# A change to a kernel

A Trainium2 kernel in raw Bass. Each change is traced through the code before it is run; then its result is given, and at the end why.

## The inputs

From the reference program:

~~~python
kernel_name = 'mk_prb_d1_jaxref_r8_3d8673'
~~~

The reference program's inputs, by name, type and shape:

~~~text
L0_attn_x: float32 [2, 1024, 256]
L0_attn_qkv_w: float32 [16, 48]
L0_attn_conv_w0: float32 [8, 1, 3, 3]
L0_attn_conv_b0: float32 [8]
L0_attn_conv_w1: float32 [8, 1, 3, 3]
L0_attn_conv_b1: float32 [8]
L0_attn_proj_w: float32 [16, 16]
L0_attn_proj_b: float32 [16]
L0_attn_ln_w: float32 [16]
L0_attn_ln_b: float32 [16]
L0_ffn_gate_weight: float32 [16, 256]
L0_ffn_e_score_correction_bias: float32 [16]
L0_ffn_gate_proj: float32 [16, 176, 256]
L0_ffn_up_proj: float32 [16, 176, 256]
L0_ffn_down_proj: float32 [16, 256, 176]
L0_ffn_shared_gate_w: float32 [352, 256]
L0_ffn_shared_up_w: float32 [352, 256]
L0_ffn_shared_down_w: float32 [256, 352]
~~~

## The kernel

This version passes the check below. Parts that the changes do not touch are left out, as marked.

~~~python
from contextlib import ExitStack
import concourse.bass as bass
from concourse import mybir
F32 = mybir.dt.float32
F32R = mybir.dt.float32r
ALU = mybir.AluOpType
ACT = mybir.ActivationFunctionType
AX = mybir.AxisListType
P = 128
B = 2
ROWS = 1024
H = 256
KT = H // P
T = B * ROWS
C = 16
TOK = H // C
WIN = 8
HD = C // 2
NE = 16
TOP = 6
I = 176
SI = 2 * I
NBLK = 4
BT = T // NBLK
TILES = BT // P
SHARED = -(-SI // P)
# ... lines 27 to 29 left out
WTILE = UP + H
SLOTS = 8
RAW = 3
LN_EPS = 1e-5
GROUPS = [(0, 3), (3, 6), (9, 6), (15, 6), (21, 4)]
COMBO = 3 * HD * P
C_QKV, C_PROJ, C_GATE = 0, 3 * C, 4 * C
C_ROW = C_GATE + KT * NE
R_BIAS, R_LNW, R_LNB, R_PB, R_CW, R_CB = 0, NE, NE + C, NE + 2 * C, NE + 3 * C, NE + 3 * C + 6 * HD
CONSTS = C_ROW + R_CB + 2 * HD
def first_unit(g):
    return sum(n for _, n in GROUPS[:g]) * NBLK
# ... lines 42 to 50 left out
class Tally:
    def __init__(self):
        self.n, self.it, self.per = 0, None, 0
    def add(self, k=1):
# ... lines 55 to 59 left out
        self.it, self.per, self.start = it, per, self.n
# ... lines 61 to 63 left out
        self.it = None
def segments(tile):
    row = (tile - SHARED) * P
    e = row // I
    cut = min(P, (e + 1) * I - row)
# ... lines 69 to 71 left out
def build(nc, x, wall, consts, out):
    ctx = ExitStack()
    with ctx:
        def sb(name, shape, dt=F32):
            return ctx.enter_context(nc.sbuf_tensor(name, shape, dt))
        def sem(name):
            return ctx.enter_context(nc.semaphore(name))
        comb_dram = nc.dram_tensor("comb_dram", [NE, T], F32).ap()
        xn_dram = nc.dram_tensor("xn_dram", [P, TOK * H], F32).ap()
        xpix = sb("xpix", [P, TOK * H])
        yacc = sb("yacc", [P, TOK * H])
        xT_hi = sb("xT_hi", [P, KT, T], F32R)
        xT_lo = sb("xT_lo", [P, KT, T], F32R)
        qkv = sb("qkv", [P, 2 * B * COMBO])
        w_hi = sb("w_hi", [P, SLOTS, WTILE], F32R)
        w_lo = sb("w_lo", [P, SLOTS, WTILE], F32R)
        raw = sb("raw", [P, RAW, WTILE])
# ... lines 89 to 93 left out
        prod = sb("prod", [P, 2, HD * P])
        cst = sb("cst", [P, CONSTS])
        ident = sb("ident", [P, P])
        mask8 = sb("mask8", [P, WIN])
        blk_hi = sb("blk_hi", [P, 3 * C * WIN], F32R)
        blk_lo = sb("blk_lo", [P, 3 * C * WIN], F32R)
        pblk = sb("pblk", [P, P])
        prow = sb("prow", [1, P])
        ones = sb("ones", [1, P])
        gw2 = sb("gw2", [P, KT, 2 * NE], F32R)
        combT = sb("combT", [P, 2, P])
        stats = sb("stats", [P, TOK, 6])
        mv = sb("mv", [P, TOK, 2])
        rstd = sb("rstd", [P, TOK])
        expo = sb("expo", [P, P])
        mx = sb("mx", [P, 2, P])
        guA = [ctx.enter_context(nc.psum_tensor(f"gate{i}", [P, BT], F32)) for i in range(2)]
        guB = [ctx.enter_context(nc.psum_tensor(f"up{i}", [P, BT], F32)) for i in range(2)]
        ps_y = ctx.enter_context(nc.psum_tensor("ps_y", [P, TILES * H], F32))
        misc = [ctx.enter_context(nc.psum_tensor(f"misc{i}", [P, 512], F32)) for i in range(2)]
        x_in = [sem(f"x_in{i}") for i in range(4)]
        cst_in, yacc_in, xn_out, comb_out = sem("cst_in"), sem("yacc_in"), sem("xn_out"), sem("comb_out")
        xn_in, out_done = sem("xn_in"), sem("out_done")
# ... lines 117 to 123 stand in the diff
        wsplit_hi, wsplit_lo = sem("wsplit_hi"), sem("wsplit_lo")
        g_ps, u_ps, sil_ok, t_ok, m_ok, ihi_ok, ilo_ok = (
            sem("g_ps"), sem("u_ps"), sem("sil_ok"), sem("t_ok"), sem("m_ok"), sem("ihi_ok"), sem("ilo_ok"))
        d_ok, y_ps, y_ok = sem("d_ok"), sem("y_ps"), sem("y_ok")
        step, sub_ok, exp_ok, att_ok, attx_ok = sem("step"), sem("sub_ok"), sem("exp_ok"), sem("att_ok"), sem("attx_ok")
        at_ps, at_sb, z_ps, z_sb = sem("at_ps"), sem("at_sb"), sem("z_ps"), sem("z_sb")
# ... lines 130 to 145 stand in the diff
            def load_raw(m):
                if m >= RAW:
                    sp.wait_ge(wsplit_hi, m - RAW + 1)
                    sp.wait_ge(wsplit_lo, m - RAW + 1)
                sp.dma_start(raw[:, m % RAW, :], wall[m]).then_inc(raw_in[m % RAW], 16)
            for q in range(4):
                sp.dma_start(xpix[:, q * 1024:(q + 1) * 1024], x_pix[:, q * 1024:(q + 1) * 1024]).then_inc(x_in[q], 16)
                if q == 0:
                    sp.dma_start(cst[:, :], consts).then_inc(cst_in, 16)
            for m in range(RAW):
# ... lines 156 to 166 stand in the diff
            sp.wait_ge(comb_out, 16)
            for g in range(1, 5):
                m0, n = GROUPS[g]
                r0 = first_unit(g) - first_unit(1)
                def comb_block(b, last, slots_new):
                    for i in range(n):
                        if not (slots_new and i < 2):
                            sp.wait_ge(t_ok, r0 + n * b + i - 1)
                        for p0, p1, e in segments(m0 + i):
                            sp.dma_start(comb[p0:p1, i % 2, :],
                                         comb_dram[e:e + 1, bass.ds(b * BT, BT)].to_broadcast([p1 - p0, BT])
                                         ).then_inc(comb_in[i % 2], 16)
                        if last and g < 4 and i < GROUPS[g + 1][1]:
                            load_raw(m0 + n + i)
                comb_block(0, False, g == 1)
                with sp.Fori(1, NBLK - 1) as b:
                    comb_block(b, False, False)
# ... lines 184 to 197 stand in the diff
            nc.gpsimd.memset(mask8[:, :], 1.0).then_inc(gen, 1)
            nc.gpsimd.memset(ones[:, :], 1.0).then_inc(masks, 1)
            nc.gpsimd.memset(expo[:, :], -0.5).then_inc(gen, 1)
            pool.wait_ge(gen, 3)
            nc.gpsimd.affine_select(out=ident[:, :], in_=ident[:, :], compare_op=ALU.not_equal, fill=1.0, base=0,
                                    pattern=[[-1, P]], channel_multiplier=1).then_inc(masks, 1)
            nc.gpsimd.affine_select(out=mask8[:, :], in_=mask8[:, :], compare_op=ALU.is_ge, fill=0.0, base=0,
                                    pattern=[[-C, WIN]], channel_multiplier=1).then_inc(gen, 1)
            pool.wait_ge(gen, 4)
            nc.gpsimd.affine_select(out=mask8[:, :], in_=mask8[:, :], compare_op=ALU.is_ge, fill=0.0, base=C - 1,
                                    pattern=[[C, WIN]], channel_multiplier=-1).then_inc(masks, 1)
            for q in range(4):
# ... lines 210 to 215 stand in the diff
                nc.gpsimd.tensor_tensor(w_lo[:, s, :], raw[:, m % RAW, :], w_hi[:, s, :].bitcast(F32), ALU.subtract
                                        ).then_inc(wsplit_lo, 1)
            def lo(u, par):
                pool.wait_ge(ihi_ok, u + 1)
                nc.gpsimd.tensor_tensor(in_lo[:, par, :], inter[:, par, :], in_hi[:, par, :].bitcast(F32), ALU.subtract
                                        ).then_inc(ilo_ok, 1)
            for m in range(RAW):
# ... lines 223 to 228 left out
            for g in range(1, 5):
                m0, n = GROUPS[g]
                U0 = first_unit(g)
                def unit_block(b, last):
                    for i in range(n):
# ... lines 234 to 237 left out
                        nc.gpsimd.tensor_tensor(sil[:, i % 2, :], sil[:, i % 2, :], comb[:, i % 2, :], ALU.mult
                                                ).then_inc(t_ok, 1)
                        lo(u - 1, (i + 1) % 2)
                        if last and g < 4 and i < GROUPS[g + 1][1]:
                            split_lo(m0 + n + i)
                with pool.Fori(0, NBLK - 1) as b:
                    unit_block(b, False)
                unit_block(NBLK - 1, True)
# ... lines 246 to 250 left out
        def _(act):
            def split_hi(m):
                act.wait_ge(raw_in[m % RAW], 16 * (m // RAW + 1))
                if m >= SLOTS:
                    act.wait_ge(d_ok, last_unit(m - SLOTS) + 1)
                nc.scalar.activation(w_hi[:, m % SLOTS, :], raw[:, m % RAW, :], ACT.Copy).then_inc(wsplit_hi, 1)
# ... lines 257 to 287 stand in the diff
                    act.wait_ge(m_ok, u - 1)
                nc.scalar.activation(sil[:, par, :], guA[par][:, :], ACT.Silu).then_inc(sil_ok, 1)
            def hi(u, par, early):
                act.wait_ge(m_ok, u + 1)
                if not early:
                    act.wait_ge(d_ok, u - 1)
                nc.scalar.activation(in_hi[:, par, :], inter[:, par, :], ACT.Copy).then_inc(ihi_ok, 1)
            for u in range(first_unit(1)):
# ... lines 296 to 302 stand in the diff
                for m in early_splits(u):
                    split_hi(m)
            for g in range(1, 5):
                m0, n = GROUPS[g]
                U0 = first_unit(g)
                def unit_block(b, last, extra):
                    for i in range(n):
# ... lines 310 to 312 left out
                        if last and g < 4 and i < GROUPS[g + 1][1]:
                            split_hi(m0 + n + i)
                        if g == 2 and i == 1:
                            act.wait_ge(sub_ok, b + 1)
                            sc = xpix[:, bass.ds(b * 1024, 1024)]
                            nc.scalar.activation(sc, sc, ACT.Exp, scale=HD ** -0.5).then_inc(exp_ok, 1)
                        if extra:
                            extra(n * b + i)
                if g < 4:
                    with act.Fori(0, NBLK - 1) as b:
                        unit_block(b, False, None)
                    unit_block(NBLK - 1, True, None)
                else:
                    def tail_step(s):
                        if s == 0:
                            act.wait_ge(att_ok, 4)
                            for cb in range(4):
                                bt, br = divmod(cb, 2)
                                src = qkv[:, cb * COMBO:cb * COMBO + HD * P]
                                dst = xpix[:, bt * 2048:(bt + 1) * 2048].rearrange(
                                    "p (i j r d) -> p r d i j", i=WIN, j=16, r=2)[:, br]
                                if br == 0:
                                    src = src.rearrange("p (d i j) -> p d i j", d=HD, i=WIN)
                                else:
                                    src = src.rearrange("p (d j i) -> p d i j", d=HD, i=WIN)
                                nc.scalar.activation(dst, src, ACT.Copy).then_inc(attx_ok, 1)
# ... lines 339 to 348 stand in the diff
                    for b in range(NBLK):
                        unit_block(b, b == NBLK - 1, tail_step)
            hi(first_unit(5) - 1, 1, False)
            for hf in range(2):
                act.wait_ge(zc_ok, hf + 1)
                nc.scalar.activation(xpix[:, hf * 2048:(hf + 1) * 2048], Z[:, hf * 2048:(hf + 1) * 2048], ACT.Square
                                     ).then_inc(sq_ok, 1)
        @block.tensor
        def _(pe):
# ... lines 358 to 372 stand in the diff
                        last = nc.tensor.matmul(ps_y[:, c * 32:c * 32 + 32], xs[:, k, c * P:(c + 1) * P], gw2[:, k, :],
# ... lines 374 to 389 stand in the diff
                pe.wait_ge(wsplit_lo, tile + 1)
                s = tile % SLOTS
                for a, (ps, done) in enumerate(((guA[par], g_ps), (guB[par], u_ps))):
                    for k in range(KT):
                        w0 = (a * KT + k) * P
                        for q, (ws, xs) in enumerate(((w_hi, xT_hi), (w_hi, xT_lo), (w_lo, xT_hi))):
                            last = nc.tensor.matmul(ps[:, :], ws[:, s, w0:w0 + P], xs[:, k, bass.ds(b * BT, BT)],
                                                    start=(k == 0 and q == 0), stop=(k == KT - 1 and q == 2))
                    last.then_inc(done, 1)
            def down(tile, u, par, first, final, blocks_before):
# ... lines 400 to 402 left out
                s = tile % SLOTS
                for t in range(TILES):
                    for q, (xs, ws) in enumerate(((in_hi, w_hi), (in_hi, w_lo), (in_lo, w_hi))):
                        last = nc.tensor.matmul(ps_y[:, t * H:(t + 1) * H], xs[:, par, t * P:(t + 1) * P],
                                                ws[:, s, UP:WTILE], start=(first and q == 0 and t % 2 == 0),
                                                stop=(final and q == 2), skip_group_check=True)
                return last
# ... lines 410 to 412 left out
            for g in range(5):
                m0, n = GROUPS[g]
                U0 = first_unit(g)
                def body(b, last_block, extra):
                    for i in range(n):
                        u = U0 + n * b + i
                        if i + 2 < n:
                            gate_up(m0 + i + 2, b, u + 2, (U0 + i) % 2 if n % 2 == 0 else (u % 2), False)
                        elif not last_block:
# ... lines 422 to 427 stand in the diff
                        last.then_inc(d_ok, 1)
# ... lines 429 to 434 stand in the diff
                        for h in range(2):
                            last = nc.tensor.transpose(misc[0][:, h * P:(h + 1) * P], prod[:, 1, h * P:(h + 1) * P], ident[:, :])
                        last.then_inc(combT_ok, 1)
                def tail_step(s):
                    for j in transposes_at(s):
                        bt, i = divmod(j, WIN)
                        pe.wait_ge(attx_ok, 4)
                        if j >= 2:
                            pe.wait_ge(at_sb, j - 1)
                        for h in range(2):
                            a0 = bt * 2048 + i * 256 + h * P
                            last = nc.tensor.transpose(misc[j % 2][:, h * P:(h + 1) * P], xpix[:, a0:a0 + P], ident[:, :])
                        last.then_inc(at_ps, 1)
                    for j in projections_at(s):
                        pe.wait_ge(at_sb, 16)
                        if j >= 2:
                            pe.wait_ge(z_sb, j - 1)
                        first = True
# ... lines 453 to 459 stand in the diff
                                first = False
                        last.then_inc(z_ps, 1)
                if g in (0, 4):
                    for b in range(NBLK):
                        body(b, b == NBLK - 1, combine_step if g == 0 else tail_step)
                else:
                    with pe.Fori(0, NBLK - 1) as b:
                        body(b, False, None)
                    body(NBLK - 1, True, None)
        @block.vector
        def _(dve):
            mine = Tally()
            def do(ins):
                ins.then_inc(step, 1)
                mine.add()
            def settle():
                dve.wait_ge(step, mine.value())
# ... lines 477 to 483 stand in the diff
                for j in range(4 * q, 4 * q + 4):
                    settle()
# ... lines 486 to 492 stand in the diff
               cst[:, C_QKV:C_QKV + 3 * C].unsqueeze(2).to_broadcast([P, 3 * C, WIN]),
# ... lines 494 to 527 stand in the diff
                return area(a, 256).rearrange("p (c e) -> p c e", e=NE)
            LOG, SC, SFC, SEL, COMB = 0, 256, 512, 768, 1024
            PAIR, GS, GR, SUM = 1280, 1280 + 384, 1280 + 448, 1280 + 512
            dve.wait_ge(logit_ok, 1)
            lg = ps_y[:, 0:512].rearrange("p (c h e) -> p h c e", h=2, e=NE)
# ... lines 533 to 580 stand in the diff
                    dve.wait_ge(t_ok, u + 1 - first_unit(1))
                else:
                    dve.wait_ge(sil_ok, u + 1)
                if not early:
                    dve.wait_ge(ilo_ok, u - 1)
                nc.vector.tensor_tensor(inter[:, par, :], guB[par][:, :], sil[:, par, :], ALU.mult).then_inc(m_ok, 1)
            def y_sum(b, tiles_done, last=False):
                dve.wait_ge(d_ok, tiles_done)
                acc = yacc[:, bass.ds(b * 1024, 1024)]
                nc.vector.tensor_tensor(acc, ps_y[:, :], acc, ALU.add).then_inc(y_ok, 1)
            for b in range(NBLK):
                for i in range(3):
                    u = 3 * b + i
# ... lines 594 to 601 stand in the diff
                k = qkv[:, bass.ds(c + 1024, 1024)]
                vv = qkv[:, bass.ds(c + 2048, 1024)]
                s = xpix[:, bass.ds(b * 1024, 1024)]
                return q, k, vv, s
            def keys(ap, d=None):
                return ap.rearrange("p (d w k) -> p d k w", d=HD, k=WIN)
            kwq = "p (k w q) -> p k w q"
            def score_ops(b):
                q, k, _, s = parts(b)
                ops = []
                s4 = s.rearrange(kwq, k=WIN, q=WIN)
                for d in range(HD):
                    qd = q.rearrange("p (d t) -> p d t", d=HD)[:, d].rearrange("p (w q) -> p w q", q=WIN)
                    kd = k.rearrange("p (d w k) -> p d k w", d=HD, k=WIN)[:, d]
                    to = s4 if d == 0 else prod[:, d % 2, :].rearrange(kwq, k=WIN, q=WIN)
                    a0 = qd.unsqueeze(1).to_broadcast([P, WIN, 16, WIN])
                    a1 = kd.unsqueeze(3).to_broadcast([P, WIN, 16, WIN])
                    ops.append((lambda to=to, a0=a0, a1=a1: tt(to, a0, a1, ALU.mult)))
                    if d:
                        ops.append((lambda d=d: tt(s, s, prod[:, d % 2, :], ALU.add)))
                return ops
            def soft_ops(b):
                q, _, vv, s = parts(b)
# ... lines 625 to 628 left out
                def top():
                    settle()
                    do(nc.vector.tensor_reduce(tm, st, AX.X, ALU.max))
                def sub():
                    settle()
                    nc.vector.tensor_tensor(sk, sk, tm.unsqueeze(1).to_broadcast([P, WIN, P]), ALU.subtract
                                            ).then_inc(sub_ok, 1)
                ops += [top, sub]
                v3 = vv.rearrange("p (d w t) -> p d w t", d=HD, t=WIN)
                q3 = q.rearrange("p (d w t) -> p d w t", d=HD, t=WIN)
                p3 = prod[:, 0, :].rearrange("p (d w t) -> p d w t", d=HD, t=WIN)
                return ops, v3, q3, p3
            def lepe_ops(b, br):
                _, v3, q3, p3 = soft_ops(b)
                taps = row[:, R_CW:R_CW + 6 * HD].rearrange("p (r t d) -> p r t d", r=2, t=3)[:, br]
                bias = row[:, R_CB:R_CB + 2 * HD].rearrange("p (r d) -> p r d", r=2)[:, br]
                def wide(ap, n):
                    return ap.unsqueeze(2).to_broadcast([P, HD, n])
                q2, v2, p2 = (t.rearrange("p d w t -> p d (w t)") for t in (q3, v3, p3))
                ops = [lambda: tt(q2, v2, wide(taps[:, 1], P), ALU.mult),
                       lambda: tt(q2, q2, wide(bias, P), ALU.add)]
                for t, (o, i) in ((0, (slice(1, 8), slice(0, 7))), (2, (slice(0, 7), slice(1, 8)))):
                    ops.append(lambda t=t: tt(p2, v2, wide(taps[:, t], P), ALU.mult))
                    ops.append(lambda o=o, i=i: tt(q3[:, :, :, o], q3[:, :, :, o], p3[:, :, :, i], ALU.add))
                return ops
            def norm_ops(b):
                _, _, _, s = parts(b)
# ... lines 656 to 658 left out
                def total():
# ... lines 660 to 666 left out
            def value_ops(b, ks, end):
                q, _, vv, s = parts(b)
                ops = []
                for n, k in enumerate(ks):
                    pk = s.rearrange("p (k t) -> p k t", k=WIN)[:, k].rearrange("p (w q) -> p w q", q=WIN)
                    vk = vv.rearrange("p (d w k) -> p k d w", d=HD, k=WIN)[:, k]
                    to = prod[:, k % 2, :].rearrange("p (d w q) -> p d w q", d=HD, q=WIN)
# ... lines 674 to 676 left out
                    if end and n == len(ks) - 1:
                        def fin(k=k):
                            settle()
                            nc.vector.tensor_tensor(q, q, prod[:, k % 2, :], ALU.add).then_inc(att_ok, 1)
# ... lines 681 to 684 left out
            dve.wait_ge(qkv_ok, 32)
            dve.wait_ge(xn_out, 16)
            for g in range(1, 4):
                m0, n = GROUPS[g]
                U0 = first_unit(g)
                def unit_block(b, br):
# ... lines 691 to 699 left out
                    assert sum(plan) == len(ops), (sum(plan), len(ops))
                    for i in range(n):
                        u = U0 + n * b + i
                        mult(u, i % 2, False, True)
                        if i == 1:
                            back = NBLK - 1 if isinstance(b, int) and b == 0 else b - 1
                            y_sum(back, U0 + n * b)
                        for _ in range(plan[i]):
                            ops.pop(0)()
                if g == 2:
                    for b in range(NBLK):
                        unit_block(b, b % 2)
                else:
                    unit_block(0, 0)
                    per = 15 if g == 1 else 11
                    with dve.Fori(1, NBLK) as b:
                        mine.enter(b - 1, per)
                        unit_block(b, 0)
                    mine.leave(NBLK - 1)
            m0, n = GROUPS[4]
            U0 = first_unit(4)
            for s in range(n * NBLK):
                b, i = divmod(s, n)
                mult(U0 + s, i % 2, False, True)
                if i == 1:
                    y_sum((b - 1) % NBLK, U0 + n * b)
            Zt = Z.rearrange("p (t c) -> p t c", c=C)
            for hf in range(2):
# ... lines 728 to 731 left out
                if hf == 0:
                    settle()
                do(nc.vector.tensor_reduce(m, z, AX.X, ALU.add))
                settle()
                do(nc.vector.tensor_scalar(m, m, 1.0 / C, None, ALU.mult))
                settle()
                nc.vector.tensor_tensor(z, z, m.unsqueeze(2).to_broadcast([P, P, C]), ALU.subtract).then_inc(zc_ok, 1)
            for hf in range(2):
                m = mx[:, hf, :]
                dve.wait_ge(sq_ok, hf + 1)
                do(nc.vector.tensor_reduce(m, xpix[:, hf * 2048:(hf + 1) * 2048].rearrange("p (t c) -> p t c", c=C), AX.X, ALU.add))
                settle()
                nc.vector.tensor_scalar(m, m, 1.0 / C, LN_EPS, ALU.mult, ALU.add).then_inc(lnv_ok, 1)
            for hf in range(2):
                z = Zt[:, hf * P:(hf + 1) * P, :]
                dve.wait_ge(lnr_ok, hf + 1)
                tt(z, z, mx[:, hf, :].unsqueeze(2).to_broadcast([P, P, C]), ALU.mult)
                tt(z, z, row[:, R_LNW:R_LNW + C].unsqueeze(1).to_broadcast([P, P, C]), ALU.mult)
                tt(z, z, row[:, R_LNB:R_LNB + C].unsqueeze(1).to_broadcast([P, P, C]), ALU.add)
            dve.wait_ge(xn_in, 16)
            tt(Z, Z, xn2, ALU.add)
            yc = yacc[:, :].rearrange("p (c t) -> p c t", c=C)
# ... lines 754 to 760 stand in the diff
    return range(4 * (s - 10), 4 * (s - 9)) if 10 <= s < 12 else range(0)
def kernel(**inputs):
    import numpy as np
    import concourse.bacc as bacc
    from concourse.bass_utils import run_bass_kernel_spmd as run
    a = {k: np.asarray(v) for k, v in inputs.items()}
    f = np.float32
    def tiles_up(w):
        w = np.concatenate([w, np.zeros((-len(w) % P, H), w.dtype)])
        return w.reshape(-1, P, KT, P).transpose(0, 3, 2, 1)
# ... lines 771 to 775 left out
    d = np.concatenate([tiles_down(a["L0_ffn_shared_down_w"].T),
                        tiles_down(a["L0_ffn_down_proj"].transpose(0, 2, 1).reshape(-1, H))])
    wall = np.ascontiguousarray(np.concatenate([g.reshape(MT, P, KT * P), u.reshape(MT, P, KT * P), d], axis=2))
    taps = np.stack([a["L0_attn_conv_w0"][:, 0, 1, :].T, a["L0_attn_conv_w1"][:, 0, :, 1].T])
    vec = np.concatenate([a["L0_ffn_e_score_correction_bias"], a["L0_attn_ln_w"], a["L0_attn_ln_b"], a["L0_attn_proj_b"],
                          taps.reshape(-1), a["L0_attn_conv_b0"], a["L0_attn_conv_b1"]])
    gate = a["L0_ffn_gate_weight"].T.reshape(KT, P, NE).transpose(1, 0, 2).reshape(P, KT * NE)
    consts = np.ascontiguousarray(np.concatenate(
        [np.tile(a["L0_attn_qkv_w"], (WIN, 1)), np.tile(a["L0_attn_proj_w"], (WIN, 1)), gate,
# ... lines 785 to 788 left out
    o = nc.dram_tensor("out", (B, ROWS, H), F32, kind="ExternalOutput").ap()
# ... lines 790 to 792 left out
~~~

## The check

Each version is built for the chip and then run in the instruction-level simulator with its race detector on. The run must end, and the outputs must be finite and agree with the reference within bounds. A version can fail by a data race, a semaphore race, a deadlock, NaN or inf, wrong values, a read of memory that it has not written, or a refusal by the build. The simulator fills memory that was never written with NaN and refuses most reads of bytes that still belong to an earlier tile. The race detector takes semaphore waits and drains, with what follows from them, as order. Queue order serves between TensorE's matmuls and transposes, except in the row-tile case below; on another engine it does not order a compute instruction's write after an earlier compute instruction's read, whatever the distance. It also counts as data races, when nothing orders them, two engines on one PSUM bank and 32-partition quadrant, reads included; two matmuls from different row tiles of one tiling mode into one bank and quadrant; and two Pool instructions in which different Q7 cores both read or both write the same 16 partitions, the cores being counted from each operand's start partition. A wait on an engine's compute instruction covers its earlier compute instructions. Most reads of SBUF or PSUM bytes last written under another tensor's name are refused, padding included.

## Change 1, to the kernel above

~~~diff
--- before.py
+++ after.py
@@ -117,7 +117,7 @@
         raw_in = [sem(f"raw_in{i}") for i in range(RAW)]
         comb_in = [sem(f"comb_in{i}") for i in range(2)]
         masks, gen, stat, rstd_ok, xn_ok = sem("masks"), sem("gen"), sem("stat"), sem("rstd_ok"), sem("xn_ok")
-        blk_ok, tp, hi_ok, lo_ok = sem("blk_ok"), sem("tp"), sem("hi_ok"), sem("lo_ok")
+        gw_ok, blk_ok, tp, hi_ok, lo_ok = sem("gw_ok"), sem("blk_ok"), sem("tp"), sem("hi_ok"), sem("lo_ok")
         logit_ok, sig_in, sig_ok, route_ok, combT_ok, combT_sb = (
             sem("logit_ok"), sem("sig_in"), sem("sig_ok"), sem("route_ok"), sem("combT_ok"), sem("combT_sb"))
         qkv_ps, qkv_ok = sem("qkv_ps"), sem("qkv_ok")
@@ -130,16 +130,16 @@
         lnv_ok, lnr_ok, sq_ok, zc_ok = sem("lnv_ok"), sem("lnr_ok"), sem("sq_ok"), sem("zc_ok")
         row = cst[:, C_ROW:CONSTS]
         xw = xpix[:, :].rearrange("p (m w) -> p m w", m=TOK)
-        attT = qkv[:, 0:4096].rearrange("p (h m b r) -> p h m b r", h=2, m=16, b=B)
+        attT = qkv[:, 0:4096].rearrange("p (m h r) -> p h m r", h=2, m=16)
         Z = qkv[:, 4096:8192]
         xn2 = qkv[:, 8192:12288]
         x_pix = x.rearrange("b (k m) w -> (b k) (m w)", m=TOK)
-        xW_hi, xW_lo = (w[:, 2:SLOTS, :].rearrange("p s w -> p (s w)")[:, 0:KT * T].rearrange("p (k t) -> p k t", k=KT)
-                        for w in (w_hi, w_lo))
-        def by_stream(ap, k, j):
-            return ap[:, k, :].rearrange("p (c b q m) -> p m b c q", c=16, b=B, q=4)[:, j]
-        def by_window(ap, k, j):
-            return ap[:, k, :].rearrange("p (b e i w a) -> p i a b w e", b=B, e=2, i=4, a=4)[:, j // 4, j % 4]
+        def lanes(ap, j):
+            return ap.rearrange("p k (w a b e i) -> p i a k b w e", a=4, b=B, e=2, i=4)[:, j // 4, j % 4]
+        def lane_runs():
+            return [(64 * l + 16 * a + 8 * b, b, slice(32 * l + a, 32 * l + 32, 4))
+                    for l in range(2) for a in range(4) for b in range(B)]
+        turn = [misc[0], misc[1], guA[0], guA[1], guB[0], guB[1]]
         block = ctx.enter_context(nc.Block())
         @block.sync
         def _(sp):
@@ -156,11 +156,11 @@
                 load_raw(m)
             sp.wait_ge(xn_ok, TOK)
             sp.dma_start(xn_dram, xpix[:, :]).then_inc(xn_out, 16)
-            sp.wait_ge(route_ok, 1)
-            for b in range(B):
-                sp.dma_start(yacc[64 * b:64 * b + 64, :].rearrange("p (c w) -> p c w", c=C),
-                             x[b].rearrange("(c r) w -> r c w", c=C)).then_inc(yacc_in, 16)
-            for m in range(RAW, GROUPS[1][0] + GROUPS[1][1]):
+            load_raw(RAW)
+            for p0, b, r in lane_runs():
+                sp.dma_start(yacc[p0:p0 + WIN, :].rearrange("p (c w) -> p c w", c=C),
+                             x[b].rearrange("(c r) w -> r c w", c=C)[r]).then_inc(yacc_in, 16)
+            for m in range(RAW + 1, GROUPS[1][0] + GROUPS[1][1]):
                 load_raw(m)
             sp.wait_ge(combT_sb, 1)
             sp.dma_start(comb_dram.rearrange("(h e) (c p) -> (e c) h p", h=2, p=P), combT[:, :, :]).then_inc(comb_out, 16)
@@ -184,14 +184,15 @@
                 comb_block(NBLK - 1, True, False)
             sp.wait_ge(xn_out, 16)
             sp.wait_ge(attx_ok, 4)
-            sp.dma_start(xn2, xn_dram).then_inc(xn_in, 16)
+            for p0, b, r in lane_runs():
+                sp.dma_start(xn2[p0:p0 + WIN, :], xn_dram[64 * b:64 * b + 64, :][r]).then_inc(xn_in, 16)
             for b in range(NBLK):
                 sp.wait_ge(y_ok, 5 * NBLK)
-                for s in range(B):
-                    sp.dma_start(out[s].rearrange("(c r) w -> r c w", c=C)[:, TILES * b:TILES * (b + 1), :],
-                                 yacc[64 * s:64 * s + 64, b * 1024:(b + 1) * 1024].rearrange("p (c w) -> p c w", c=TILES)
+                for p0, s, r in lane_runs():
+                    sp.dma_start(out[s].rearrange("(c r) w -> r c w", c=C)[r, TILES * b:TILES * (b + 1), :],
+                                 yacc[p0:p0 + WIN, b * 1024:(b + 1) * 1024].rearrange("p (c w) -> p c w", c=TILES)
                                  ).then_inc(out_done, 16)
-            sp.wait_ge(out_done, 16 * B * NBLK)
+            sp.wait_ge(out_done, 16 * 16 * NBLK)
         @block.gpsimd
         def _(pool):
             nc.gpsimd.memset(ident[:, :], 0.0).then_inc(gen, 1)
@@ -210,6 +211,10 @@
                 pool.wait_ge(stat, q + 1)
                 nc.gpsimd.tensor_tensor(rstd[:, 4 * q:4 * q + 4], mv[:, 4 * q:4 * q + 4, 1], expo[:, 0:4], ALU.pow
                                         ).then_inc(rstd_ok, 1)
+                pool.wait_ge(rstd_ok, q + 1)
+                for j in range(4 * q, 4 * q + 4):
+                    nc.gpsimd.tensor_scalar(xw[:, j, :], xw[:, j, :], mv[:, j, 0:1], rstd[:, j:j + 1], ALU.subtract, ALU.mult
+                                            ).then_inc(xn_ok, 1)
             def split_lo(m):
                 s = m % SLOTS
                 pool.wait_ge(wsplit_hi, m + 1)
@@ -257,31 +262,26 @@
             for j in range(TOK):
                 act.wait_ge(tp, j + 1)
                 for k in range(KT):
-                    src = misc[j % 2][:, k * P:(k + 1) * P]
-                    nc.scalar.activation(by_stream(xT_hi, k, j), src.rearrange("p (b c q) -> p b c q", b=B, q=4), ACT.Copy)
-                    last = nc.scalar.activation(by_window(xW_hi, k, j), src.rearrange("p (b w e) -> p b w e", b=B, e=2),
-                                                ACT.Copy)
+                    src = turn[j % len(turn)][:, k * P:(k + 1) * P].rearrange("p (b w e) -> p b w e", b=B, e=2)
+                    last = nc.scalar.activation(lanes(xT_hi, j)[:, k], src, ACT.Copy)
                 last.then_inc(hi_ok, 1)
-            for m in range(2):
-                split_hi(m)
+                if j in WSPLIT_AT:
+                    split_hi(WSPLIT_AT.index(j))
             act.wait_ge(sig_in, 1)
             nc.scalar.activation(prod[:, 0, 256:512], prod[:, 0, 0:256], ACT.Sigmoid).then_inc(sig_ok, 1)
-            for bt in range(B):
-                for i in range(WIN):
-                    for jh in range(2):
-                        n = (bt * WIN + i) * 2 + jh
-                        act.wait_ge(qkv_ps, n + 1)
-                        src = misc[n % 2][:, 0:3 * C * WIN].rearrange("p (t r d j) -> p r t d j", t=3, r=2, j=WIN)
-                        for br in range(2):
-                            c0 = (bt * 2 + br) * COMBO
-                            dst = qkv[:, c0:c0 + COMBO].rearrange("p (t d k) -> p t d k", t=3, d=HD)
-                            if br == 0:
-                                dst = dst[:, :, :, i * 16 + jh * 8:i * 16 + jh * 8 + 8]
-                            else:
-                                dst = dst.rearrange("p t d (j i) -> p i t d j", i=WIN)[:, i, :, :, jh * 8:jh * 8 + 8]
-                            last = nc.scalar.activation(dst, src[:, br], ACT.Copy)
-                        last.then_inc(qkv_ok, 1)
-            split_hi(2)
+            def qkv_store(n):
+                bt, i, jh = n // 16, n // 2 % WIN, n % 2
+                act.wait_ge(qkv_ps, n + 1)
+                src = misc[n % 2][:, 0:3 * C * WIN].rearrange("p (t r d j) -> p r t d j", t=3, r=2, j=WIN)
+                for br in range(2):
+                    c0 = (bt * 2 + br) * COMBO
+                    dst = qkv[:, c0:c0 + COMBO].rearrange("p (t d k) -> p t d k", t=3, d=HD)
+                    if br == 0:
+                        dst = dst[:, :, :, i * 16 + jh * 8:i * 16 + jh * 8 + 8]
+                    else:
+                        dst = dst.rearrange("p t d (j i) -> p i t d j", i=WIN)[:, i, :, :, jh * 8:jh * 8 + 8]
+                    last = nc.scalar.activation(dst, src[:, br], ACT.Copy)
+                last.then_inc(qkv_ok, 1)
             def silu(u, par, early):
                 act.wait_ge(g_ps, u + 1)
                 if not early:
@@ -296,7 +296,9 @@
                 silu(u, u % 2, u < 2)
                 if u:
                     hi(u - 1, (u - 1) % 2, u < 3)
-                if u == COMB_AT + 1:
+                for n in qkv_jobs(u - 2):
+                    qkv_store(n)
+                if u == COMB_AT + 2:
                     act.wait_ge(combT_ok, 1)
                     nc.scalar.activation(combT[:, :, :], misc[0][:, 0:2 * P].rearrange("p (h q) -> p h q", h=2),
                                          ACT.Copy).then_inc(combT_sb, 1)
@@ -339,10 +341,12 @@
                         for j in transposes_at(s - 1):
                             bt, i = divmod(j, WIN)
                             act.wait_ge(at_ps, j + 1)
-                            src = misc[j % 2][:, 0:2 * P].rearrange("p (h r a) -> p h a r", h=2, a=4)
-                            dst = attT[:, :, 4 * (i % 4):4 * (i % 4) + 4, bt, :].rearrange(
-                                "p h a (r e) -> p e h a r", e=2)[:, i // 4]
-                            nc.scalar.activation(dst, src, ACT.Copy).then_inc(at_sb, 1)
+                            for f in range(2):
+                                src = misc[j % 2][:, 0:2 * P].rearrange("p (g n f a) -> p f g n a", g=4, n=WIN, f=2)[:, f]
+                                dst = qkv[:, 0:4096].rearrange("p (v a g f e b n) -> p v e b f g n a", v=4, a=4, g=4, f=2, e=2, b=B
+                                                               )[:, i % 4, i // 4, bt, f]
+                                last = nc.scalar.activation(dst, src, ACT.Copy)
+                            last.then_inc(at_sb, 1)
                         for j in projections_at(s - 1):
                             act.wait_ge(z_ps, j + 1)
                             nc.scalar.activation(Z[:, j * 512:(j + 1) * 512], misc[j % 2][:, :], ACT.Copy).then_inc(z_sb, 1)
@@ -358,15 +362,16 @@
             pe.wait_ge(masks, 3)
             for j in range(TOK):
                 pe.wait_ge(xn_ok, j + 1)
-                if j >= 2:
-                    pe.wait_ge(hi_ok, j - 1)
-                    pe.wait_ge(lo_ok, j - 1)
+                if j >= len(turn):
+                    pe.wait_ge(hi_ok, j + 1 - len(turn))
+                    pe.wait_ge(lo_ok, j + 1 - len(turn))
                 for k in range(KT):
-                    last = nc.tensor.transpose(misc[j % 2][:, k * P:(k + 1) * P], xw[:, j, k * P:(k + 1) * P], ident[:, :])
+                    last = nc.tensor.transpose(turn[j % len(turn)][:, k * P:(k + 1) * P], xw[:, j, k * P:(k + 1) * P],
+                                               ident[:, :])
                 last.then_inc(tp, 1)
             pe.wait_ge(hi_ok, TOK)
             pe.wait_ge(lo_ok, TOK)
-            pe.wait_ge(blk_ok, 1)
+            pe.wait_ge(gw_ok, 1)
             for c in range(TOK):
                 for a, xs in enumerate((xT_hi, xT_lo)):
                     for k in range(KT):
@@ -374,16 +379,16 @@
                                                 start=(c == 0 and a == 0 and k == 0), stop=(a == 1 and k == 1),
                                                 skip_group_check=True)
             last.then_inc(logit_ok, 1)
-            for bt in range(B):
-                for i in range(WIN):
-                    for jh in range(2):
-                        n = (bt * WIN + i) * 2 + jh
-                        if n >= 2:
-                            pe.wait_ge(qkv_ok, n - 1)
-                        for s, (xs, ws) in enumerate(((xW_hi, blk_hi), (xW_lo, blk_hi), (xW_hi, blk_lo))):
-                            last = nc.tensor.matmul(misc[n % 2][:, 0:3 * C * WIN], xs[:, jh, (bt * WIN + i) * P:(bt * WIN + i + 1) * P], ws[:, :],
-                                                    start=(s == 0), stop=(s == 2))
-                        last.then_inc(qkv_ps, 1)
+            def qkv_job(n):
+                bt, i, jh = n // 16, n // 2 % WIN, n % 2
+                if n == 0:
+                    pe.wait_ge(blk_ok, 1)
+                if n >= 2:
+                    pe.wait_ge(qkv_ok, n - 1)
+                for q, (xs, ws) in enumerate(((xT_hi, blk_hi), (xT_lo, blk_hi), (xT_hi, blk_lo))):
+                    last = nc.tensor.matmul(misc[n % 2][:, 0:3 * C * WIN], xs[:, jh, 8 * bt + i:T:16], ws[:, :],
+                                            start=(q == 0), stop=(q == 2))
+                last.then_inc(qkv_ps, 1)
             def gate_up(tile, b, u, par, early):
                 if not early:
                     pe.wait_ge(m_ok, u - 1)
@@ -422,6 +427,9 @@
                             gate_up(m0 + i + 2 - n, b + 1, u + 2, (U0 + i) % 2 if n % 2 == 0 else (u % 2), False)
                         elif g < 4:
                             gate_up(m0 + i + 2, 0, u + 2, i % 2 if n % 2 == 0 else u % 2, False)
+                        if g == 0:
+                            for n_job in qkv_jobs(u)[:2]:
+                                qkv_job(n_job)
                         before = None if g == 0 and isinstance(b, int) and b == 0 else g * NBLK + b
                         par = i % 2 if n % 2 == 0 else u % 2
                         last = down(m0 + i, u, par, i == 0, i == n - 1, before)
@@ -429,6 +437,8 @@
                         if extra:
                             extra(n * b + i)
                 def combine_step(s):
+                    for n_job in qkv_jobs(s)[2:]:
+                        qkv_job(n_job)
                     if s == COMB_AT:
                         pe.wait_ge(route_ok, 1)
                         pe.wait_ge(qkv_ok, 32)
@@ -453,7 +463,7 @@
                         for m in range(2 * j, 2 * j + 2):
                             for h in range(2):
                                 dst = misc[j % 2][:, ((m % 2) * 2 + h) * P:((m % 2) * 2 + h + 1) * P]
-                                nc.tensor.matmul(dst, attT[:, h, m].rearrange("p b r -> p (b r)"), pblk[:, :],
+                                nc.tensor.matmul(dst, attT[:, h, m], pblk[:, :],
                                                  start=first, stop=False, skip_group_check=True)
                                 last = nc.tensor.matmul(dst, ones[0:1, :], prow[0:1, :], start=False, stop=True,
                                                         skip_group_check=True)
@@ -477,7 +487,7 @@
             def tt(o, a, b, op):
                 settle()
                 do(nc.vector.tensor_tensor(o, a, b, op))
-            for q in range(4):
+            def norms(q):
                 dve.wait_ge(x_in[q], 16)
                 for j in range(4 * q, 4 * q + 4):
                     do(nc.vector.bn_stats(stats[:, j, :], xw[:, j, :]))
@@ -486,7 +496,26 @@
                     do(nc.vector.bn_aggr(mv[:, j, :], stats[:, j, :]))
                 settle()
                 nc.vector.tensor_scalar_add(mv[:, 4 * q:4 * q + 4, 1], mv[:, 4 * q:4 * q + 4, 1], LN_EPS).then_inc(stat, 1)
+            def low(j):
+                dve.wait_ge(hi_ok, j + 1)
+                for k in range(KT):
+                    src = turn[j % len(turn)][:, k * P:(k + 1) * P].rearrange("p (b w e) -> p b w e", b=B, e=2)
+                    last = nc.vector.tensor_tensor(lanes(xT_lo, j)[:, k], src, lanes(xT_hi, j)[:, k].bitcast(F32), ALU.subtract)
+                last.then_inc(lo_ok, 1)
+            norms(0)
+            norms(1)
+            for q in range(2):
+                for j in range(4 * q, 4 * q + 4):
+                    low(j)
+                norms(q + 2)
             dve.wait_ge(cst_in, 16)
+            gate = cst[:, C_GATE:C_GATE + KT * NE].rearrange("p (k e) -> p k e", k=KT)
+            do(nc.vector.tensor_copy(gw2[:, :, 0:NE], gate))
+            settle()
+            nc.vector.tensor_tensor(gw2[:, :, NE:2 * NE], gate, gw2[:, :, 0:NE].bitcast(F32), ALU.subtract
+                                    ).then_inc(gw_ok, 1)
+            for j in range(2 * 4, TOK):
+                low(j)
             dve.wait_ge(masks, 3)
             blk = prod[:, 1, 0:3 * C * WIN]
             tt(blk.rearrange("p (c j) -> p c j", j=WIN),
@@ -494,34 +523,13 @@
                mask8[:, :].unsqueeze(1).to_broadcast([P, 3 * C, WIN]), ALU.mult)
             settle()
             do(nc.vector.tensor_copy(blk_hi[:, :], blk))
-            tt(blk_lo[:, :], blk, blk_hi[:, :].bitcast(F32), ALU.subtract)
             tt(pblk[:, :].rearrange("p (j c) -> p j c", c=C),
                cst[:, C_PROJ:C_PROJ + C].unsqueeze(1).to_broadcast([P, WIN, C]),
                mask8[:, :].unsqueeze(2).to_broadcast([P, WIN, C]), ALU.mult)
             do(nc.vector.tensor_copy(prow[0:1, :].rearrange("p (j c) -> p j c", c=C),
                                      row[0:1, R_PB:R_PB + C].unsqueeze(1).to_broadcast([1, WIN, C])))
-            gate = cst[:, C_GATE:C_GATE + KT * NE].rearrange("p (k e) -> p k e", k=KT)
-            do(nc.vector.tensor_copy(gw2[:, :, 0:NE], gate))
             settle()
-            nc.vector.tensor_tensor(gw2[:, :, NE:2 * NE], gate, gw2[:, :, 0:NE].bitcast(F32), ALU.subtract
-                                    ).then_inc(blk_ok, 1)
-            def low(j):
-                dve.wait_ge(tp, j + 1)
-                dve.wait_ge(hi_ok, j + 1)
-                for k in range(KT):
-                    src = misc[j % 2][:, k * P:(k + 1) * P]
-                    nc.vector.tensor_tensor(by_stream(xT_lo, k, j), src.rearrange("p (b c q) -> p b c q", b=B, q=4),
-                                            by_stream(xT_hi, k, j).bitcast(F32), ALU.subtract)
-                    last = nc.vector.tensor_tensor(by_window(xW_lo, k, j), src.rearrange("p (b w e) -> p b w e", b=B, e=2),
-                                                   by_window(xW_hi, k, j).bitcast(F32), ALU.subtract)
-                last.then_inc(lo_ok, 1)
-            for j in range(TOK):
-                dve.wait_ge(rstd_ok, j // 4 + 1)
-                nc.vector.tensor_scalar(xw[:, j, :], xw[:, j, :], mv[:, j, 0:1], rstd[:, j:j + 1], ALU.subtract, ALU.mult
-                                        ).then_inc(xn_ok, 1)
-                if j:
-                    low(j - 1)
-            low(TOK - 1)
+            nc.vector.tensor_tensor(blk_lo[:, :], blk, blk_hi[:, :].bitcast(F32), ALU.subtract).then_inc(blk_ok, 1)
             def area(a, n):
                 return prod[:, a // 1024, a % 1024:a % 1024 + n]
             def ce(a):
@@ -533,48 +541,57 @@
             do(nc.vector.tensor_copy(ce(LOG), lg[:, 0]))
             settle()
             nc.vector.tensor_tensor(ce(LOG), lg[:, 1], ce(LOG), ALU.add).then_inc(sig_in, 1)
-            dve.wait_ge(sig_ok, 1)
-            do(nc.vector.tensor_tensor(ce(SFC), ce(SC), row[:, R_BIAS:R_BIAS + NE].unsqueeze(1).to_broadcast([P, TOK, NE]),
-                                       ALU.add))
+            routing = []
+            def later(make):
+                def run_it():
+                    settle()
+                    do(make())
+                routing.append(run_it)
+            row_bias = row[:, R_BIAS:R_BIAS + NE].unsqueeze(1).to_broadcast([P, TOK, NE])
+            def choice():
+                dve.wait_ge(sig_ok, 1)
+                do(nc.vector.tensor_tensor(ce(SFC), ce(SC), row_bias, ALU.add))
+            routing.append(choice)
             v = area(SFC, 256).rearrange("p (n f) -> p n f", f=4)
             pr = area(PAIR, 384).rearrange("p (n s) -> p n s", s=6)
-            settle()
-            do(nc.vector.tensor_tensor(pr[:, :, 0:2], v[:, :, 0:2], v[:, :, 2:4], ALU.add))
-            do(nc.vector.tensor_tensor(pr[:, :, 2:4], v[:, :, 0:4:2], v[:, :, 1:4:2], ALU.add))
-            do(nc.vector.tensor_tensor(pr[:, :, 4:5], v[:, :, 0:1], v[:, :, 3:4], ALU.add))
-            do(nc.vector.tensor_tensor(pr[:, :, 5:6], v[:, :, 1:2], v[:, :, 2:3], ALU.add))
-            settle()
-            do(nc.vector.tensor_reduce(area(GS, 64), pr, AX.X, ALU.max))
-            settle()
+            for to, left, right in ((slice(0, 2), slice(0, 2), slice(2, 4)), (slice(2, 4), slice(0, 4, 2), slice(1, 4, 2)),
+                                    (slice(4, 5), slice(0, 1), slice(3, 4)), (slice(5, 6), slice(1, 2), slice(2, 3))):
+                later(lambda to=to, left=left, right=right: nc.vector.tensor_tensor(
+                    pr[:, :, to], v[:, :, left], v[:, :, right], ALU.add))
+            later(lambda: nc.vector.tensor_reduce(area(GS, 64), pr, AX.X, ALU.max))
             def ranks(values, n, dst):
-                beats = yacc[:, 0:TOK * n * n].rearrange("p (c e f) -> p c e f", c=TOK, e=n)
-                for e in range(n):
+                beats = xpix[:, 0:TOK * n * n].rearrange("p (c e f) -> p c e f", c=TOK, e=n)
+                def compare(e):
                     mine_e = values[:, :, e:e + 1]
                     if e:
                         do(nc.vector.tensor_tensor(beats[:, :, e, 0:e], values[:, :, 0:e],
                                                    mine_e.to_broadcast([P, TOK, e]), ALU.is_ge))
+                    else:
+                        settle()
+                        dve.wait_ge(xn_out, 16)
                     do(nc.vector.tensor_tensor(beats[:, :, e, e:n], values[:, :, e:n],
                                                mine_e.to_broadcast([P, TOK, n - e]), ALU.is_gt))
+                for e in range(n):
+                    routing.append(lambda e=e: compare(e))
+                for c in range(0, TOK, 8):
+                    later(lambda c=c: nc.vector.tensor_reduce(dst[:, c:c + 8], beats[:, c:c + 8], AX.X, ALU.add))
+            gr = area(GR, 64)
+            ranks(area(GS, 64).rearrange("p (c g) -> p c g", g=4), 4, gr.rearrange("p (c g) -> p c g", g=4))
+            later(lambda: nc.vector.tensor_scalar(gr, gr, 2.0, None, ALU.is_lt))
+            later(lambda: nc.vector.tensor_tensor(v, v, gr.unsqueeze(2).to_broadcast([P, 64, 4]), ALU.mult))
+            ranks(ce(SFC), NE, ce(SEL))
+            later(lambda: nc.vector.tensor_scalar(ce(SEL), ce(SEL), float(TOP), None, ALU.is_lt))
+            later(lambda: nc.vector.tensor_tensor(ce(SEL), ce(SEL), ce(SC), ALU.mult))
+            total = area(SUM, 16)
+            later(lambda: nc.vector.tensor_reduce(total, ce(SEL), AX.X, ALU.add))
+            later(lambda: nc.vector.tensor_scalar_add(total, total, 1e-20))
+            later(lambda: nc.vector.reciprocal(total, total))
+            later(lambda: nc.vector.tensor_tensor(ce(SEL), ce(SEL), total.unsqueeze(2).to_broadcast([P, TOK, NE]), ALU.mult))
+            def weights():
                 settle()
-                do(nc.vector.tensor_reduce(dst, beats, AX.X, ALU.add))
-                settle()
-            ranks(area(GS, 64).rearrange("p (c g) -> p c g", g=4), 4, area(GR, 64).rearrange("p (c g) -> p c g", g=4))
-            do(nc.vector.tensor_scalar(area(GR, 64), area(GR, 64), 2.0, None, ALU.is_lt))
-            tt(v, v, area(GR, 64).unsqueeze(2).to_broadcast([P, 64, 4]), ALU.mult)
-            settle()
-            ranks(ce(SFC), NE, ce(SEL))
-            do(nc.vector.tensor_scalar(ce(SEL), ce(SEL), float(TOP), None, ALU.is_lt))
-            tt(ce(SEL), ce(SEL), ce(SC), ALU.mult)
-            settle()
-            do(nc.vector.tensor_reduce(area(SUM, 16), ce(SEL), AX.X, ALU.add))
-            settle()
-            do(nc.vector.tensor_scalar_add(area(SUM, 16), area(SUM, 16), 1e-20))
-            settle()
-            do(nc.vector.reciprocal(area(SUM, 16), area(SUM, 16)))
-            tt(ce(SEL), ce(SEL), area(SUM, 16).unsqueeze(2).to_broadcast([P, TOK, NE]), ALU.mult)
-            settle()
-            nc.vector.tensor_scalar(area(COMB, 256).rearrange("p (e c) -> p c e", e=NE), ce(SEL), 2.5, None, ALU.mult
-                                    ).then_inc(route_ok, 1)
+                nc.vector.tensor_scalar(area(COMB, 256).rearrange("p (e c) -> p c e", e=NE), ce(SEL), 2.5, None, ALU.mult
+                                        ).then_inc(route_ok, 1)
+            routing.append(weights)
             def mult(u, par, early, routed):
                 dve.wait_ge(u_ps, u + 1)
                 if routed:
@@ -594,8 +611,11 @@
                     mult(u, u % 2, u < 2, False)
                     if b and i == 1:
                         if b == 1:
-                            dve.wait_ge(yacc_in, 32)
+                            dve.wait_ge(yacc_in, 16 * 16)
                         y_sum(b - 1, 3 * b)
+                    for _ in range(ROUTE_PLAN[u] if u < len(ROUTE_PLAN) else 0):
+                        routing.pop(0)()
+            assert not routing
             def parts(b):
                 c = b * COMBO
                 q = qkv[:, bass.ds(c, 1024)]
@@ -754,7 +774,11 @@
             tt(yc, yc, Z.rearrange("p (t c) -> p c t", c=C), ALU.add)
             settle()
             y_sum(NBLK - 1, first_unit(5))
-COMB_AT = 5
+COMB_AT = 8
+ROUTE_PLAN = (7, 9, 5, 4, 4, 5, 5)
+WSPLIT_AT = (9, 12, 15)
+def qkv_jobs(s):
+    return range(4 * s, 4 * s + 4) if 0 <= s < 8 else range(0)
 def transposes_at(s):
     return range(2 * (s - 2), 2 * (s - 1)) if 2 <= s < 10 else range(0)
 def projections_at(s):
~~~

### Trace

1. The hunks, in order.
 - Semaphores: `gw_ok` is added.
 - Views: `attT` becomes (m h r). The `xW_*` aliases in `w_hi`/`w_lo` go. `lanes`, `lane_runs` and `turn` (six PSUM banks) arrive.
 - SP start: the `route_ok` wait goes, `load_raw(3)` moves up, and `yacc` is loaded by 16 DMAs.
 - SP end: `xn2` is loaded by 16 DMAs on `xn_in`. `out` is stored by 16 DMAs per block, with a total wait of 1024.
 - Pool: it normalises `xw` and increments `xn_ok`.
 - ACT: one hi copy per half, splits at j = 9, 12, 15, `qkv_store` inside group 0, the combT copy at `COMB_AT + 2`, and new `attT` stores.
 - PE: six-bank rotation, a `gw_ok` wait, `qkv_job` inside group 0, and the new `attT` operand.
 - DVE: `norms`/`low` interleaved, gate split earlier, routing queued as closures with scratch in `xpix`, `yacc_in` wait 256.
 - Constants: `COMB_AT = 8`, `ROUTE_PLAN`, `WSPLIT_AT`, `qkv_jobs`.

2. Token order. `lanes` puts token (b, row kk = 2w+e, m = 4i+a) at column 64w+16a+8b+4e+i. Output block c holds columns 128c+p, so p = 64l+16a+8b+4e+i and w = 2c+l. The row in x is 16kk+m = 64c+32l+16e+4i+a. `lane_runs` gives p0 = 64l+16a+8b with r = 32l+a+4n and n = 4e+i, the same row. For a=3, l=0 the slice is 3, 7, ..., 31, eight rows for eight partitions. Loads and stores of `yacc` agree with it.

3. Stationary operand of qkv: `xs[:, jh, 8 * bt + i:T:16]` takes 2048/16 = 128 columns. It fixes b = bt and (e, i') = (i//4, i%4), and runs over (w, a), as `by_window` did. The free-dimension step stays inside one row of the tensor.

4. `attT`. The strides of (v a g f e b n) are 1024, 256, 64, 32, 16, 8, 1, total 4096. With g = (h, l), h falls at 128 and l at 64, and m = 4v+a falls at 256m. That is "(m h r)". Source w = 16l+2n+f, so kk = 32l+4n+2f+e. The wanted partition 64l+16(2f+e)+8b+n equals 64l+32f+16e+8b+n. Each access has three free dimensions. The values agree.

5. Does the startup rotation deadlock? DVE runs norms 0, 1, low 0..3, norms 2, low 4..7, norms 3, low 8..15. low(3) needs `hi_ok` 4, hence `tp` 4, hence `xn_ok` 4, hence `stat` 1. Transposes 4..7 need `stat` 2, and j=6 needs `lo_ok` 1. Transpose 8 needs `stat` 3, set after low(3). At j=15 the PE wait is for 10. All are reachable. `low` waits `hi_ok` j+1, so ACT and DVE read a bank one after the other, and PE rewrites it only after both.

6. Pool normalisation: `stat` q+1 covers DVE's `bn_aggr` and its earlier reads of `xw`. `rstd_ok` covers Pool's own pow. Operands are SBUF, and each core stays in its own partitions. SP waits `xn_ok` 16 before storing.

7. Ranks scratch in `xpix`: up to 16·16·16 = 4096 columns. The transposes have read it before `logit_ok`. The DMA read closes with `dve.wait_ge(xn_out, 16)` in `compare(0)`, and `settle()` there covers the preceding reductions. Comparisons write disjoint parts. PAIR overlaps `blk`, last read by the `blk_lo` instruction. The LOG copy comes later on DVE, and waiting on its `step` covers that read.

8. Routing count: 1+4+1 = 6; ranks of 4 add 4+2 for 12; two more make 14; ranks of 16 add 18 for 32; then 2, 4 and 1 give 39. The plan 7+9+5+4+4+5+5 is 39, so the assertion holds. It ends at u=6, before PE waits `route_ok` at 8.

9. Interleaved qkv. PE at u=0 issues jobs 0, 1, down(0), then jobs 2, 3. Job 2 needs `qkv_ok` 1, stored in ACT iteration 2 after silu(2) and hi(1). gate_up(2) was issued before, and `mult(1)` needs `ilo_ok` 0 or is early. At u=3, job 12 needs `qkv_ok` 11, stored at ACT iteration 4, whose `hi(3)` needs `d_ok` 2. Job 14 needs 13, at ACT iteration 5, whose `hi(4)` needs `d_ok` 3; down(2) is done. At s=8 PE waits `qkv_ok` 32; ACT iteration 9 needs `g_ps` 10 (PE at 7) and `d_ok` 7. The combT copy at u=10 follows. `early_splits` is left out, but none of the printed waits forms a cycle.

10. Is the first use of gate banks safe? PE waits `hi_ok` and `lo_ok` 16 before going on. down(0) overwrites logits in `ps_y` after in_hi of unit 0, which follows `mult(0)`, and that follows DVE's reads behind the LOG copy's settled step. `gw_ok` covers gw2. `blk_ok` now sits on the last instruction of that block, covering `blk_hi`, `pblk` and `prow`.

11. DMA totals. `yacc_in`: 2·4·2 = 16 DMAs × 16 = 256, and DVE waits `16 * 16`. `out_done`: 16·4·16 = 1024, waited in full. `xn_in`: the loop `for p0, b, r in lane_runs():` issues 16 DMAs, each `.then_inc(xn_in, 16)`, total 256. The consumer stands outside every hunk: `dve.wait_ge(xn_in, 16)` followed by `tt(Z, Z, xn2, ALU.add)`. Formerly one DMA gave the whole 16. Now 16 is one sixteenth of the count.

12. Does another chain cover the other fifteen? SP's next wait is `y_ok` 20, the last of which comes from DVE's own final `y_sum`, after this read. `attx_ok` 4 precedes the DMAs. No printed wait mentions `xn_in` again. The Trainium skill ("DMA: Bandwidth & Descriptors") says completion is not FIFO per issuing engine and that two DMAs in flight on one semaphore can fill each other's count. So the value 16 can be made from any of the sixteen DMAs' increments, with nothing ordering them. The wait itself is therefore ambiguous. The read of `xn2` on all 128 partitions behind it is also unordered with most of the writes. The bytes were written earlier as `qkv`, so it is no unwritten read, and timing will probably have the data landed.

13. Weighing: layouts, routing, rotation and deadlock paths close. The fault is the stale threshold on `xn_in`, present on every schedule. The ambiguous wait is met before the DVE read that it should guard, so a semaphore race is forecast first. A data race on `xn2` is the close second, if the detector pins the 16 to one DMA.

Verdict before the run: it fails with a semaphore race (chance of passing: 4 in 100).

### Result

The version failed with a semaphore race.

~~~text
SemaphoreRace: DVE (I-5270) waits for semaphore $108 xn_in >= 16, which can be met by SP (I-505) (incremented it to 16) and also by SP (I-520) (incremented it to 256): on hardware the wait may pass after either.
~~~

## Trying a fix

Step 11 found this fault, and step 12 the ambiguity. `dve.wait_ge(xn_in, 16)` is DVE I-5270; SP I-505 brings $108 to 16 and SP I-520 to 256. The wait must ask for all sixteen increments, 16 * 16; `yacc_in` and `out_done` already have full counts.

~~~diff
--- before.py
+++ after.py
@@ -769,5 +769,5 @@
                 tt(z, z, row[:, R_LNW:R_LNW + C].unsqueeze(1).to_broadcast([P, P, C]), ALU.mult)
                 tt(z, z, row[:, R_LNB:R_LNB + C].unsqueeze(1).to_broadcast([P, P, C]), ALU.add)
-            dve.wait_ge(xn_in, 16)
+            dve.wait_ge(xn_in, 16 * 16)
             tt(Z, Z, xn2, ALU.add)
             yc = yacc[:, :].rearrange("p (c t) -> p c t", c=C)
~~~

At 256 every one of the sixteen loads has completed, so the wait has one meaning and orders the read of all 128 partitions of `xn2`. The total is exactly 256, and SP issues the loads after `attx_ok` 4, independently of DVE's last `y_sum`, so no deadlock arises. The remaining risk is a second fault near the end, such as wrong values from the new `attT` or `xn2` order; recounting the partitions finds them in agreement. Chance of passing: 90 in 100.

The patched version passed the check.

The pass confirms the threshold of 256 and shows that the end of the program hid no second fault for this check; the patched version was not run on a chip. The patch cures the fault: the wait asks for the increments of the sixteen loads that its read uses, and for nothing beyond them. It gives up no part of the change, and the printed code shows no other wait to mend.

## Why change 1 failed

For the check, a wait must not be satisfiable by different increments that nothing orders. Before the change one DMA brought `xn_in` to its whole count of 16, so the old threshold meant that all of `xn2` had landed.

A chip could be harmed (not run). The Trainium skill's DMA page says that only the full count means landed data, and that DMAs sharing a semaphore fill each other's counts. By its rule for choosing engines, an eight-partition DMA likely uses eight, and the sequencer posts the other eight increments at once. Two issued DMAs could then reach 16 with no data landed, and old `qkv` bytes would be added.

The trace in hindsight. The forecast before the first run was right. Steps 11 and 12 decided it: the first compared the new total with the untouched wait, and the second looked for another chain and found none printed. Recounts agree: 39 routing closures against a plan of 39, `yacc_in` 256, `out_done` 1024, `y_ok` 20, `hi_ok` 10 at j=15.

The patched version keeps every line of the change, so the doubts about layout, bank rotation, deadlock and routing scratch are settled for the check. Step 9 left `early_splits` unseen, and step 12's "timing will probably have the data landed" is a guess. The data race on `xn2` named as the close second has the same cause, and the check finds none in the patched version.

To carry over. When one DMA is split into several that increment the same semaphore, recompute every wait on that semaphore, including waits outside the edited hunks, as 16 times the number of DMAs that the wait must cover. A count below the total is sound only where the increments it leaves out are ordered after the wait or after the increments it counts; here nothing ordered them so, and the read needed all sixteen loads.
